# A change to a kernel

A Trainium2 kernel in raw Bass. Each change is traced through the code before it is run; then its result is given, and at the end why.

## The inputs

From the reference program:

~~~python
kernel_name = 'mk_xattn_ffn_d1_seqx_r8_6ff82c'
~~~

The reference program's inputs, by name, type and shape:

~~~text
x: float32 [16, 256, 128]
ctx_1024: float32 [16, 1601, 128]
L0_xattn_wq: float32 [128, 128]
L0_xattn_bq: float32 [128]
L0_xattn_wk: float32 [128, 128]
L0_xattn_bk: float32 [128]
L0_xattn_wv: float32 [128, 128]
L0_xattn_bv: float32 [128]
L0_xattn_wo: float32 [128, 128]
L0_xattn_bo: float32 [128]
L0_ffn_gate_w: float32 [32, 128]
L0_ffn_gate_bias: float32 [32]
L0_ffn_w_gate: float32 [32, 64, 128]
L0_ffn_w_up: float32 [32, 64, 128]
L0_ffn_w_down: float32 [32, 128, 64]
L0_ffn_sh_gate: float32 [128, 128]
L0_ffn_sh_up: float32 [128, 128]
L0_ffn_sh_down: float32 [128, 128]
~~~

## The kernel

This version passes the check below. Parts that the changes do not touch are left out, as marked.

~~~python
from contextlib import ExitStack
import numpy as np
import concourse.bass as bass
from concourse import mybir
F32 = mybir.dt.float32
BF16 = mybir.dt.bfloat16
ALU = mybir.AluOpType
ACT = mybir.ActivationFunctionType
AX = mybir.AxisListType
P = 128
B, SQ, D = 16, 256, 128
SK = 1601
NH, DH = 16, 8
QB = SQ // P
NC = (SK + P - 1) // P
LAST = SK - (NC - 1) * P
PAIRS = NH // 2
NPAIR = B * PAIRS
# ... lines 19 to 21 left out
ROWS = NCOPY * DH
VW = 32
NE, NI, TOPK, TOPG, NG = 32, 64, 8, 4, 8
EPJ = P // NI
UNITS = NE // EPJ
TB = 512
TT = TB // P
NBLK = B * SQ // TB
EPS = 1e-5
SCALE = 2.5
QSCALE = float(1.0 / np.sqrt(np.float32(DH)))
BANK = 512
# ... lines 34 to 43 stand in the diff
    def __init__(self, eng, sem, base=0):
        self.eng, self.sem, self.base, self.n = eng, sem, base, 0
    def mark(self, ins):
        ins.then_inc(self.sem, 1)
        self.n += 1
    def wait(self):
        self.eng.wait_ge(self.sem, self.base + self.n)
    def wait_apart(self, passed):
        self.wait()
        self.eng.sem_inc(passed, 1)
def project(nc, io, ke, qe, ve, kx, qx, qm):
    with ExitStack() as ctx:
        sb = lambda name, shape, dt=F32: ctx.enter_context(nc.sbuf_tensor(name, shape, dt))
        sem = lambda name: ctx.enter_context(nc.semaphore(name))
        two = lambda name: [sem(f"{name}{s}") for s in range(2)]
        wq, wk, wv = sb("wq", [P, D]), sb("wk", [P, D]), sb("wv", [P, D])
        bqk = sb("bqk", [P, 3])
        bv = sb("bv", [P, D])
        ident = sb("ident1", [P, P])
        eps = sb("eps1", [P, 1])
        ctxt = sb("ctxt", [P, 2, SK])
        xin = sb("xin", [P, 2, QB, D])
        kr = sb("kr", [P, 2, SK])
        kp = sb("kp", [P, 2, 3, SK], BF16)
        qf, qr = sb("qf", [P, 2, SQ]), sb("qr", [P, 2, SQ])
# ... lines 69 to 73 left out
        ps = ctx.enter_context(nc.psum_tensor("ps1", [P, 8 * BANK], F32))
# ... lines 75 to 77 left out
        t_ps = ps[:, 7 * BANK:7 * BANK + SQ]
        const_in, const_ready = sem("const_in"), sem("const_ready")
        ctx_in, x_in = two("ctx_in"), two("x_in")
        stored = two("stored")
        k_done, k_high, k_rest = sem("k_done"), sem("k_high"), sem("k_rest")
        k_middle, k_split, q_split = sem("k_middle"), sem("k_split"), sem("q_split")
        v_done, v_ready = sem("v_done"), sem("v_ready")
        var_ready, std_ready = sem("var_ready"), sem("std_ready")
        x_normed, x_turned, xt_ready = sem("x_normed"), sem("x_turned"), sem("xt_ready")
        q_done, q_whole, q_high = sem("q_done"), sem("q_whole"), sem("q_high")
        q_rest, q_middle = sem("q_rest"), sem("q_middle")
        dve_step, passed = sem("dve_step1"), sem("passed1")
# ... lines 90 to 95 left out
        def _(pool):
            for s in range(2):
                pool.sem_inc(stored[s], 16)
# ... lines 99 to 111 left out
        def _(sp):
            xs = io["x"].rearrange("b (t p) d -> b p t d", p=P)
            def load_x(n, s):
                sp.dma_start(xin[:, s], xs[bass.ds(n, 1)].rearrange("a p t d -> p (a t) d")).then_inc(x_in[s], 16)
            def load_ctx(n, s):
                sp.dma_start(ctxt[:, s], io["ctxT"][bass.ds(n, 1)].rearrange("a c k -> (a c) k")).then_inc(ctx_in[s], 16)
            load_x(0, 0)
            sp.dma_start(wk[:], io["wkT"]).then_inc(const_in, 16)
# ... lines 120 to 126 left out
            def batch(i, s, last=False):
# ... lines 128 to 138 left out
                for c, part in enumerate(COPIES_Q):
                    sp.dma_start(qe[bass.ds(b, 1), :, c].rearrange("a r q -> (a r) q"), qp[:, s, part]).then_inc(stored[s], 16)
                sp.wait_ge(k_split, b + 1)
                for c, part in enumerate(COPIES_K):
                    sp.dma_start(ke[bass.ds(b, 1), :, c].rearrange("a r k -> (a r) k"), kp[:, s, part]).then_inc(stored[s], 16)
# ... lines 144 to 148 left out
            for s in range(2):
                sp.wait_ge(stored[s], STORES * B // 2 + 16)
        @block.tensor
        def _(pe):
            pe.wait_ge(const_in, CONSTS)
            pe.sem_inc(v_done, 1)
            with pe.Fori(0, B // 2) as i:
                for s in range(2):
# ... lines 157 to 159 left out
                    for a in range(0, SK, BANK):
                        w = min(BANK, SK - a)
                        last = nc.tensor.matmul(k_ps[:, a:a + w], wk[:], ctxt[:, s, a:a + w], start=True, stop=True)
                    last.then_inc(k_done, 1)
                    for g, chunks in enumerate(GROUPS):
                        pe.wait_ge(v_ready, NG4 * n + g + 1)
                        for c in chunks:
                            w = min(P, SK - c * P)
                            last = nc.tensor.matmul(v_ps[g % 2][0:w, c % 4], ctxt[:, s, c * P:c * P + w], wv[:], start=True, stop=True)
                        last.then_inc(v_done, 1)
                        if g == 0:
                            pe.wait_ge(x_normed, n + 1)
                            for t in range(QB):
                                last = nc.tensor.transpose(t_ps[:, t * P:(t + 1) * P], xn[:, s, t], ident[:])
                            last.then_inc(x_turned, 1)
# ... lines 175 to 179 left out
        def _(act):
            act.wait_ge(const_in, CONSTS)
            act.wait_ge(const_ready, 7)
            act.sem_inc(q_whole, 1)
# ... lines 184 to 188 left out
            def batch(i, s, last=False):
# ... lines 190 to 194 left out
                nc.scalar.copy(xt[:, s], t_ps).then_inc(xt_ready, 1)
                act.wait_ge(k_rest, n + 2)
                nc.scalar.copy(kp[:, s, 1], kr[:, s]).then_inc(k_middle, 1)
# ... lines 198 to 202 left out
                nc.scalar.copy(qp[:, s, 0], qf[:, s]).then_inc(q_high, 1)
                act.wait_ge(q_rest, n + 1)
                nc.scalar.copy(qp[:, s, 1], qr[:, s]).then_inc(q_middle, 1)
# ... lines 206 to 212 left out
        def _(dve):
            dve.sem_inc(k_rest, 1)
            dve.sem_inc(v_ready, 2)
            PER = QB + 1
            step = Steps(dve, dve_step)
            def norm_a(n, s, uses):
# ... lines 219 to 222 left out
                step.wait_apart(passed)
                for t in range(QB):
                    last = nc.vector.bn_aggr(mv[:, s, t], st[:, s, t])
                last.then_inc(var_ready, 1)
            def norm_b(n, s):
                dve.wait_ge(std_ready, n + 1)
                step.mark(nc.vector.reciprocal(rr[:, s], rs[:, s]))
                step.wait()
                for t in range(QB):
                    last = nc.vector.tensor_scalar(xn[:, s, t], xin[:, s, t], mv[:, s, t, 0:1], rr[:, s, t:t + 1], ALU.subtract, ALU.mult)
                last.then_inc(x_normed, 1)
            def values(n, s, g):
# ... lines 235 to 237 left out
                for h in range(2):
                    out = vs[0:w, s, :, chunks[0]:chunks[-1] + 1, 9 * h:9 * h + DH].rearrange("p n c d -> p c n d")
                    src = v_ps[g % 2][0:w, 0:len(chunks)].rearrange("p c (n h d) -> p c n h d", h=2, d=DH)[:, :, :, h]
                    bias = bv[0:w].rearrange("p (n h d) -> p n h d", h=2, d=DH)[:, :, h].unsqueeze(1).broadcast_to([w, len(chunks), PAIRS, DH])
                    ins = nc.vector.tensor_tensor(out, src, bias, ALU.add)
                ins.then_inc(v_ready, 1)
            def batch(i, s, last=False):
# ... lines 245 to 256 left out
                if not last:
# ... lines 258 to 262 left out
            for s in range(SLOTS):
# ... lines 264 to 268 left out
            with dve.Fori(0, B // 2 - 1) as i:
                for s in range(2):
                    batch(i, s)
            for s in range(2):
                batch(B // 2 - 1, s, last=s == 1)
def attend(nc, io, ke, qe, ve, kx, qx, qm, att, wh, wl):
    with ExitStack() as ctx:
        sb = lambda name, shape, dt=F32: ctx.enter_context(nc.sbuf_tensor(name, shape, dt))
        sem = lambda name: ctx.enter_context(nc.semaphore(name))
# ... lines 278 to 316 stand in the diff
        def _(pool):
            nc.gpsimd.memset(w_all[:, 3 * ALL * P:], 0.0).then_inc(const_ready, 1)
            pool.wait_ge(const_in, 32)
            nc.gpsimd.tensor_copy(identb[:], ident[:]).then_inc(const_ready, 1)
            def split(i, t, step):
                n, _, _ = of(i, t)
                a = t % 2
                pool.wait_ge(neg_ready, n + 1)
                pool.sem_inc(passed, 1)
                step.mark(nc.gpsimd.tensor_copy(neg_parts[:, a, :, 0], neg[:, a]))
                step.wait()
                step.mark(nc.gpsimd.tensor_tensor(neg_rest[:, a], neg[:, a], neg_parts[:, a, :, 0], ALU.subtract))
                step.wait_apart(passed)
                step.mark(nc.gpsimd.tensor_copy(neg_parts[:, a, :, 1], neg_rest[:, a]))
                step.wait()
                nc.gpsimd.tensor_tensor(neg_parts[:, a, :, 2], neg_rest[:, a], neg_parts[:, a, :, 1], ALU.subtract).then_inc(neg_split, 1)
# ... lines 333 to 344 stand in the diff
                        step.mark(nc.gpsimd.tensor_copy(wh[:, at], w_all[:, at]))
                    if t == 1:
                        step.wait()
# ... lines 348 to 354 stand in the diff
            sp.dma_start(ident[:], io["ident"]).then_inc(const_in, 16)
            sp.dma_start(pick[:], io["pick"]).then_inc(const_in, 16)
            kep = ke.rearrange("b (n h r) c k -> (b n) h (r c) k", h=2, r=DH)
            qep = qe.rearrange("b (n h r) c q -> (b n) h (r c) q", h=2, r=DH)
            vep = ve.rearrange("b n p w -> (b n) p w")
            def load(i, t):
                n, s, uses = of(i, t)
                at = bass.ds(n, 1)
                sp.wait_ge(pair_done[s], uses + 1)
                for h in range(2):
                    rows, cols = slice(64 * h, 64 * h + ROWS), slice(SQ * h, SQ * h + SQ)
                    sp.dma_start(qm[s][rows, cols], qep[at, h].rearrange("a r q -> (a r) q")).then_inc(loaded[s], 16)
# ... lines 367 to 375 stand in the diff
            for t in range(3):
                load(0, t)
# ... lines 378 to 392 stand in the diff
            for s in range(SLOTS):
                pe.sem_inc(pair_done[s], 1)
            pe.wait_ge(const_in, 32)
            pe.wait_ge(const_ready, 3)
# ... lines 397 to 422 stand in the diff
                w = P if c < NC - 1 else LAST
                nc.tensor.matmul(s_ps[bank][0:w, :], kx[s][:, c * P:c * P + w], qx[s][:, :], start=True, stop=True).then_inc(scored, 1)
            def weigh(i, t, k):
                n, s, uses = of(i, t)
                g, h = k // 2, k % 2
                if k == 0:
                    pe.wait_ge(evacuated, n + 1)
# ... lines 430 to 436 stand in the diff
                if k == WEIGHS - 1:
# ... lines 438 to 454 stand in the diff
                        c += 1
                    elif what == "M":
                        if ahead:
# ... lines 458 to 522 stand in the diff
                                        AX.X, ALU.max).then_inc(max_reduced, 1)
            def negate(i, t):
# ... lines 525 to 546 stand in the diff
                for u in range(MU):
# ... lines 548 to 561 stand in the diff
        sem = lambda name: ctx.enter_context(nc.semaphore(name))
        ident = sb("ident3", [P, P])
        identb = sb("identb3", [P, P], BF16)
        wo, gw = sb("wo", [P, D]), sb("gw", [P, NE])
        bo, gb = sb("bo", [P, D]), sb("gb", [P, NE])
        eps = sb("eps3", [P, 1])
        wg, wu = sb("wg", [P, UNITS + 1, P]), sb("wu", [P, UNITS + 1, P])
        wd = sb("wd", [P, UNITS + 1, D])
        spread_f = sb("spread_f", [3 * NE, UNITS, P])
        spread = sb("spread", [3 * NE, UNITS, P], BF16)
        x1 = [sb(f"x1{s}", [P, TT, D]) for s in range(2)]
# ... lines 573 to 579 stand in the diff
        biased, masked, left = sb("biased", [P, TT, NE]), sb("masked", [P, TT, NE]), sb("left", [P, TT, NE])
        hi, lo = sb("hi", [P, TT * NG, 2]), sb("lo", [P, TT * NG, 2])
        top, second = sb("top", [P, TT * NG]), sb("second", [P, TT * NG])
        gscore, gleft = sb("gscore", [P, TT, NG]), sb("gleft", [P, TT, NG])
        best = sb("best", [P, TT, 8])
        total = sb("total", [P, TT])
        cw, cr = sb("cw", [P, TT, NE]), sb("cr", [P, TT, NE])
        cp = sb("cp", [P, TT, 3, NE], BF16)
        sg = [sb(f"sg{n}", [P, TB]) for n in range(2)]
        gu = [sb(f"gu{n}", [P, TB]) for n in range(2)]
        hid = [sb(f"hid{n}", [P, TB]) for n in range(2)]
        y = sb("y", [P, TT, D])
        ps = ctx.enter_context(nc.psum_tensor("ps3", [P, 8 * BANK], F32))
        bank = lambda n: ps[:, n * BANK:(n + 1) * BANK]
        g_ps, u_ps, c_ps = [bank(0), bank(1)], [bank(2), bank(3)], [bank(4), bank(5)]
        y_ps = bank(6).rearrange("p (t d) -> p t d", t=TT)
        z_ps = bank(7)
        z_tiles = z_ps.rearrange("p (t d) -> p t d", t=TT)
        z_bf = z_ps.bitcast(BF16)[0:3 * NE, 0:TB]
        const_in, const_ready = sem("const_in3"), sem("const_ready3")
        x_in, ob_ready = sem("x_in3"), sem("ob_ready")
        pe_stage, act_stage, dve_stage = sem("pe_stage"), sem("act_stage"), sem("dve_stage")
        gated, up, spreaded = sem("gated"), sem("up"), sem("spreaded")
        silued, multiplied, hidden = sem("silued"), sem("multiplied"), sem("hidden")
        y_done, y_ready, y_stored = sem("y_done"), sem("y_ready"), sem("y_stored")
# ... lines 605 to 611 stand in the diff
            for k in range(ALL):
                prepare(0, 0, k)
            with eng.Fori(0, NBLK // 2 - 1) as i:
                for s in range(2):
                    expert_block(2 * i + s, s, lambda k: prepare(2 * i + s + 1, 1 - s, k))
            expert_block(NBLK - 2, 0, lambda k: prepare(NBLK - 1, 1, k))
            expert_block(NBLK - 1, 1, lambda k: None)
        @block.gpsimd
        def _(pool):
            nc.gpsimd.memset(eps[:], EPS).then_inc(const_ready, 1)
            pool.wait_ge(const_in, 16 * CONSTS)
# ... lines 623 to 632 stand in the diff
                pool.sem_inc(gathers, 1)
                gather(n)
        @block.sync
        def _(sp):
            xt = io["x"].rearrange("b (t p) d -> p (b t) d", p=P)
            ot_ = out.rearrange("b (t p) d -> p (b t) d", p=P)
            for t, name in ((ident, "ident"), (wo, "woT"), (gw, "gate_wT"), (spread_f, "spread")):
# ... lines 640 to 643 left out
            for t, name, shared in ((wg, "w_gateT", "sh_gateT"), (wu, "w_upT", "sh_upT"), (wd, "w_downT", "sh_downT")):
                sp.dma_start(t[:, 0:UNITS], io[name].rearrange("p (j n) -> p j n", n=P)).then_inc(const_in, 16)
                sp.dma_start(t[:, UNITS], io[shared]).then_inc(const_in, 16)
            def store(n):
                sp.wait_ge(y_ready, n + 2)
                sp.dma_start(ot_[:, bass.ds(TT * n, TT)], y[:]).then_inc(y_stored, 16)
            with sp.Fori(0, NBLK - 1) as n:
                sp.wait_ge(dve_stage, DVE_ST * n + 1)
                sp.dma_start(xin[:], xt[:, bass.ds(TT * n + TT, TT)]).then_inc(x_in, 16)
                store(n)
            store(NBLK - 1)
            sp.wait_ge(y_stored, 16 * NBLK + 16)
        @block.tensor
        def _(pe):
# ... lines 658 to 669 stand in the diff
                    pe.wait_ge(dve_stage, DVE_ST * n + 3)
# ... lines 671 to 677 stand in the diff
                    pe.wait_ge(dve_stage, DVE_ST * n + 4)
                    for t in range(TT):
                        last = nc.tensor.transpose(z_bf[:, t * P:(t + 1) * P], cp[:, t].rearrange("p c e -> p (c e)"), identb[:])
                else:
                    return
                last.then_inc(pe_stage, 1)
            def down(n, j):
                if j == 0:
                    pe.wait_ge(y_ready, n + 1)
                if j < UNITS:
                    pe.wait_ge(hidden, UNITS * n + j + 3)
                else:
                    pe.wait_ge(multiplied, ALL * n + j + 2)
                act_in = hid[j % 2] if j < UNITS else gu[j % 2]
                for t in range(TT):
                    last = nc.tensor.matmul(y_ps[:, t], act_in[:, t * P:(t + 1) * P], wd[:, j],
                                            start=j == 0 and t == 0, stop=j == ALL - 1, skip_group_check=True)
                if j == ALL - 1:
                    last.then_inc(y_done, 1)
            def expert_block(n, s, stage):
                for j in range(ALL):
                    if j == 0:
                        pe.wait_ge(act_stage, ACT_ST * (n + 1))
# ... lines 701 to 706 left out
                    if j < UNITS:
                        pe.wait_ge(hidden, UNITS * n + j + 1)
                        nc.tensor.matmul(c_ps[a], spread[:, j], ct[s][:], start=True, stop=True).then_inc(spreaded, 1)
                    if j:
                        down(n, j - 1)
                    stage(j)
                down(n, ALL - 1)
            blocks(pe, prepare, expert_block)
        @block.scalar
# ... lines 716 to 735 stand in the diff
                ins.then_inc(act_stage, 1)
            def expert_block(n, s, stage):
                for j in range(ALL):
                    m = ALL * n + j
# ... lines 740 to 743 left out
            act.sem_inc(silued, 1)
            blocks(act, prepare, expert_block)
        @block.vector
        def _(dve):
            dve.wait_ge(const_in, 16 * CONSTS)
            step = Steps(dve, dve_step)
            def prepare(n, s, k):
                    flat = lambda t: t[:].rearrange("p t e -> p (t e)")
# ... lines 752 to 758 stand in the diff
                    elif k == 4:
                        step.wait()
                        for t in range(TT):
                            step.mark(nc.vector.bn_stats(st[:, t], x1[s][:, t]))
                        step.wait_apart(passed)
                        for t in range(TT):
# ... lines 765 to 778 stand in the diff
                        step.wait()
                        step.mark(nc.vector.tensor_tensor(biased[:], score[:], gb[:].unsqueeze(1).broadcast_to([P, TT, NE]), ALU.add))
                        step.wait()
                        four = flat(biased).rearrange("p (g a b) -> p g a b", a=2, b=2)
                        step.mark(nc.vector.tensor_tensor(hi[:], four[:, :, :, 0], four[:, :, :, 1], ALU.max))
                        step.mark(nc.vector.tensor_tensor(lo[:], four[:, :, :, 0], four[:, :, :, 1], ALU.min))
                        step.wait()
                        step.mark(nc.vector.tensor_tensor(top[:], hi[:, :, 0], hi[:, :, 1], ALU.max))
                        step.mark(nc.vector.tensor_tensor(second[:], hi[:, :, 0], hi[:, :, 1], ALU.min))
                        step.mark(nc.vector.tensor_tensor(lo[:, :, 0], lo[:, :, 0], lo[:, :, 1], ALU.max))
                        step.wait()
                        step.mark(nc.vector.tensor_tensor(second[:], second[:], lo[:, :, 0], ALU.max))
                        step.wait()
                        step.mark(nc.vector.tensor_tensor(flat(gscore), top[:], second[:], ALU.add))
                    elif k == 12:
                        step.wait_apart(passed)
                        for t in range(TT):
                            step.mark(nc.vector.max(best[:, t], gscore[:, t]))
                        step.wait()
                        step.mark(nc.vector.memset(best[:, :, TOPG:8], UNMATCHED))
                        step.wait_apart(passed)
                        for t in range(TT):
                            step.mark(nc.vector.match_replace(gleft[:, t], best[:, t], gscore[:, t], REPLACED))
                        step.wait()
                        step.mark(nc.vector.tensor_tensor(gleft[:], gleft[:], gscore[:], ALU.is_lt))
                        step.wait()
# ... lines 805 to 807 left out
                        step.wait_apart(passed)
                        for t in range(TT):
                            step.mark(nc.vector.max(best[:, t], masked[:, t]))
                    elif k == 13:
                        step.wait_apart(passed)
                        for t in range(TT):
                            step.mark(nc.vector.match_replace(left[:, t], best[:, t], masked[:, t], REPLACED))
                        step.wait()
                        step.mark(nc.vector.tensor_tensor(left[:], left[:], masked[:], ALU.is_lt))
                        step.wait()
                        step.mark(nc.vector.tensor_tensor(cw[:], score[:], left[:], ALU.mult))
                        step.wait()
                        step.mark(nc.vector.tensor_reduce(total[:], cw[:], AX.X, ALU.add))
                        step.wait()
                        step.mark(nc.vector.tensor_scalar(total[:], total[:], 1e-20, None, ALU.add))
                        step.wait()
                        step.mark(nc.vector.reciprocal(total[:], total[:]))
                        step.wait()
                        step.mark(nc.vector.scalar_tensor_tensor(cw[:], cw[:], SCALE, total[:].unsqueeze(2).broadcast_to([P, TT, NE]), ALU.mult, ALU.mult))
                        step.wait()
                        step.mark(nc.vector.tensor_copy(cp[:, :, 0], cw[:]))
                        step.wait()
                        step.mark(nc.vector.tensor_tensor(cr[:], cw[:], cp[:, :, 0], ALU.subtract))
                        step.wait()
                        step.mark(nc.vector.tensor_copy(cp[:, :, 1], cr[:]))
                        step.wait()
                        nc.vector.tensor_tensor(cp[:, :, 2], cr[:], cp[:, :, 1], ALU.subtract).then_inc(dve_stage, 1)
                        assert step.n == STEPS
            def expert_block(n, s, stage):
                for j in range(ALL):
# ... lines 838 to 840 left out
                    nc.vector.tensor_tensor(gu[a][:], sg[a][:], u_ps[a], ALU.mult).then_inc(multiplied, 1)
                    if j < UNITS:
                        dve.wait_ge(multiplied, m + 2)
                        dve.wait_ge(spreaded, UNITS * n + j + 1)
                        nc.vector.tensor_tensor(hid[a][:], gu[a][:], c_ps[a], ALU.mult).then_inc(hidden, 1)
# ... lines 846 to 849 left out
            dve.sem_inc(multiplied, 1)
            dve.sem_inc(hidden, 2)
            dve.sem_inc(y_ready, 1)
            dve.sem_inc(y_stored, 16)
            blocks(dve, prepare, expert_block)
INPUTS = {
    "x": (B, SQ, D), "ctxT": (B, D, SK), "wqT": (D, D), "wkT": (D, D), "wvT": (D, D), "woT": (D, D),
# ... lines 857 to 863 stand in the diff
    qe = nc.dram_tensor("q_parts", (B, P, NCOPY, SQ), BF16).ap()
# ... lines 865 to 871 stand in the diff
            kx, qx, qm = slots("kx", SK), slots("qx", 2 * SQ), slots("qm", 2 * SQ)
            project(nc, io, ke, qe, ve, kx, qx, qm)
# ... lines 874 to 883 stand in the diff
            if (r % NE) % EPJ == m // NI:
                spread[r, (r % NE) // EPJ, m] = 1
    return {"ident": np.eye(P, dtype=np.float32), "pick": pick, "spread": spread}
def kernel(x, ctx_1024, L0_xattn_wq, L0_xattn_bq, L0_xattn_wk, L0_xattn_bk, L0_xattn_wv, L0_xattn_bv,
           L0_xattn_wo, L0_xattn_bo, L0_ffn_gate_w, L0_ffn_gate_bias, L0_ffn_w_gate, L0_ffn_w_up,
           L0_ffn_w_down, L0_ffn_sh_gate, L0_ffn_sh_up, L0_ffn_sh_down):
    import concourse.bacc as bacc
    from concourse.bass_utils import run_bass_kernel_spmd
# ... lines 892 to 898 stand in the diff
        "w_downT": host(L0_ffn_w_down).transpose(0, 2, 1).reshape(UNITS, P, D).transpose(1, 0, 2).reshape(P, UNITS * D),
        "sh_gateT": host(L0_ffn_sh_gate).T, "sh_upT": host(L0_ffn_sh_up).T, "sh_downT": host(L0_ffn_sh_down).T,
        **constants(),
    }
    nc = bacc.Bacc("TRN2", target_bir_lowering=False, num_devices=1)
    arrays, io = {}, {}
    for name, shape in INPUTS.items():
        a = np.ascontiguousarray(given[name])
        assert a.shape == shape, (name, a.shape)
        arrays[f"in_{name}"] = a
        io[name] = nc.dram_tensor(f"in_{name}", shape, mybir.dt.from_np(a.dtype), kind="ExternalInput").ap()
    out = nc.dram_tensor("out", (B, SQ, D), F32, kind="ExternalOutput").ap()
# ... lines 911 to 913 left out
~~~

## The check

Each version is built for the chip and then run in the instruction-level simulator with its race detector on. The run must end, and the outputs must be finite and agree with the reference within bounds. A version can fail by a data race, a semaphore race, a deadlock, NaN or inf, wrong values, a read of memory that it has not written, or a refusal by the build. The simulator fills memory that was never written with NaN and refuses most reads of bytes that still belong to an earlier tile. The race detector takes semaphore waits and drains, with what follows from them, as order. Queue order serves between TensorE's matmuls and transposes, except in the row-tile case below; on another engine it does not order a compute instruction's write after an earlier compute instruction's read, whatever the distance. It also counts as data races, when nothing orders them, two engines on one PSUM bank and 32-partition quadrant, reads included; two matmuls from different row tiles of one tiling mode into one bank and quadrant; and two Pool instructions in which different Q7 cores both read or both write the same 16 partitions, the cores being counted from each operand's start partition. A wait on an engine's compute instruction covers its earlier compute instructions. Most reads of SBUF or PSUM bytes last written under another tensor's name are refused, padding included.

## Change 1, to the kernel above

~~~diff
--- before.py
+++ after.py
@@ -34,10 +34,11 @@
 REPLACED = -3.3e38
 UNMATCHED = -3.0e38
 SLOTS = 4
+CT = P // VW
 KEYS_OF = ((0, 401), (401, 400), (801, 400), (1201, 400))
 QUARTERS = len(KEYS_OF)
 ALL = UNITS + 1
-PIECES = NPAIR // SLOTS - 1
+PIECES = B - 1
 PIECE = -(-3 * ALL * P // PIECES)
 F32R = mybir.dt.float32r
 class Steps:
@@ -278,39 +279,42 @@
         slots = lambda name: [sem(f"{name}{s}") for s in range(SLOTS)]
         ident = sb("ident2", [P, P])
         identb = sb("identb2", [P, P], BF16)
-        pick = sb("pick", [P, 2 * (DH + 1)])
+        pick = sb("pick", [P, 2, 4, VW])
         vx = [sb(f"vx{s}", [P, NC * VW]) for s in range(SLOTS)]
         prob = [sb(f"prob{s}", [P, NC, 2 * SQ]) for s in range(2)]
         part_max = sb("part_max", [P, 2, 4, QUARTERS])
         neg, neg_rest = sb("neg", [P, 2, 4]), sb("neg_rest", [P, 2, 4])
         neg_parts = sb("neg_parts", [P, 2, 4, 3], BF16)
         neg_rows = [sb(f"neg_rows{s}", [3, 4 * P], BF16) for s in range(2)]
-        ev = [sb(f"ev{s}", [P, 2 * SQ]) for s in range(2)]
-        rsum = sb("rsum", [P, 2, 4])
+        ev = [sb(f"ev{s}", [P, 2 * SQ]) for s in range(PAIRS)]
+        inverse = sb("inverse", [P, SQ])
         w_all = sb("w_all", [P, PIECES * PIECE])
         ps = ctx.enter_context(nc.psum_tensor("ps2", [P, 8 * BANK], F32))
         s_ps = [ps[:, n * BANK:(n + 1) * BANK] for n in range(3)]
         m_ps = [ps[:, n * BANK:(n + 1) * BANK] for n in range(3, 6)]
         o_ps = ps[:, 6 * BANK:7 * BANK]
-        w_ps = ps[:, 7 * BANK:7 * BANK + 4 * (DH + 1)]
-        t_ps = ps[:, 7 * BANK + 128:7 * BANK + 128 + 4 * P // 2].bitcast(BF16)[0:3]
+        w_ps = ps[:, 7 * BANK:8 * BANK]
+        t_ps = [s_ps[n][:, 0:2 * P].bitcast(BF16)[0:3] for n in range(3)]
         const_in, const_ready = sem("const_in2"), sem("const_ready2")
         w_in = sem("w_in")
         loaded, pair_done, neg_stored = slots("loaded"), slots("pair_done"), slots("neg_stored")
         max_scored, max_reduced = sem("max_scored"), sem("max_reduced")
         neg_ready, neg_split = sem("neg_ready"), sem("neg_split")
-        neg_turned, neg_copied = sem("neg_turned"), sem("neg_copied")
         scored, exped = sem("scored"), sem("exped")
         evacuated, picked, normalised = sem("evacuated"), sem("picked"), sem("normalised")
-        pool_step, dve_step, passed = sem("pool_step2"), sem("dve_step2"), sem("passed2")
+        inverted, pool_step, passed = sem("inverted"), sem("pool_step2"), sem("passed2")
         block = ctx.enter_context(nc.Block())
         MU = 4 * QUARTERS
-        BODY = SLOTS * NC
-        LOOPS = NPAIR // SLOTS - 1
+        TURN = 7
+        USES = NC + 1
+        BODY = PAIRS * USES
+        LOOPS = B - 1
         EVAC = 1
         WEIGHS = 2 * (NC // 4) + 1
         def of(i, t):
-            return SLOTS * i + t, t % SLOTS, i + t // SLOTS
+            return PAIRS * i + t, t % SLOTS, PAIRS // SLOTS * i + t // SLOTS
+        def use(c):
+            return c + (c >= TURN)
         def ring(x, body):
             return x % 3, x - 3 if x >= 3 else max(y for y in range(body) if y % 3 == x) - body
         @block.gpsimd
@@ -333,12 +337,12 @@
             first = Steps(pool, pool_step)
             split(0, 0, first)
             split(0, 1, first)
-            PER = 3 * SLOTS + 1
+            PER = 3 * PAIRS + 1
             pool.wait_ge(w_in, 16 * 6)
             pool.wait_ge(const_ready, 3)
             with pool.Fori(0, LOOPS) as i:
                 step = Steps(pool, pool_step, 6 + PER * i)
-                for t in range(SLOTS):
+                for t in range(PAIRS):
                     split(i, t + 2, step)
                     if t == 0:
                         at = bass.ds(i * PIECE, PIECE)
@@ -348,7 +352,7 @@
                         nc.gpsimd.tensor_tensor(wl[:, at], w_all[:, at], wh[:, at].bitcast(F32), ALU.subtract)
             i = LOOPS
             step = Steps(pool, pool_step, 6 + PER * i)
-            for t in range(SLOTS - 2):
+            for t in range(PAIRS - 2):
                 split(i, t + 2, step)
         @block.sync
         def _(sp):
@@ -367,9 +371,12 @@
                     sp.dma_start(kx[s][rows, :], kep[at, h].rearrange("a r k -> (a r) k")).then_inc(loaded[s], 16)
                     sp.dma_start(qx[s][rows, cols], qep[at, h].rearrange("a r q -> (a r) q")).then_inc(loaded[s], 16)
                 sp.dma_start(vx[s][:], vep[at].rearrange("a p w -> (a p) w")).then_inc(loaded[s], 16)
-            def store_neg(i, t):
+            def store_neg(i, t, first=False):
                 n, s, uses = of(i, t)
-                sp.wait_ge(neg_copied, n + 1)
+                if first:
+                    sp.wait_ge(exped, 3)
+                else:
+                    sp.wait_ge(exped, USES * (n - 1) + TURN + 1 + 3)
                 for h in range(2):
                     sp.dma_start(qx[s][64 * h + ROWS:64 * h + ROWS + 3, SQ * h:SQ * h + SQ],
                                  neg_rows[t % 2][:, SQ * h:SQ * h + SQ]).then_inc(neg_stored[s], 16)
@@ -378,15 +385,15 @@
             for k, (name, shared) in enumerate((("w_gateT", "sh_gateT"), ("w_upT", "sh_upT"), ("w_downT", "sh_downT"))):
                 sp.dma_start(w_all[:, k * ALL * P:(k * ALL + UNITS) * P], io[name]).then_inc(w_in, 16)
                 sp.dma_start(w_all[:, (k * ALL + UNITS) * P:(k + 1) * ALL * P], io[shared]).then_inc(w_in, 16)
-            store_neg(0, 0)
+            store_neg(0, 0, first=True)
             with sp.Fori(0, LOOPS) as i:
-                for t in range(SLOTS):
+                for t in range(PAIRS):
                     load(i, t + 3)
                     store_neg(i, t + 1)
             i = LOOPS
-            load(i, 3)
-            store_neg(i, 1)
-            for t in range(1, SLOTS - 1):
+            for t in range(PAIRS - 1):
+                if t + 3 < PAIRS:
+                    load(i, t + 3)
                 store_neg(i, t + 1)
         @block.tensor
         def _(pe):
@@ -397,26 +404,30 @@
             def max_unit(i, t, u, prologue=False):
                 n, s, uses = of(i, t)
                 x = MU * (t if prologue else t - 2) + u
-                bank, before = ring(x + (MU * (SLOTS - 2) if prologue else 0), MU * SLOTS)
+                bank, before = ring(x + (MU * (PAIRS - 2) if prologue else 0), MU * PAIRS)
                 if u == 0:
                     pe.wait_ge(loaded[s], 16 * 7 * (uses + 1))
                 if not prologue:
-                    pe.wait_ge(max_reduced, 2 * MU + MU * SLOTS * i + before + 1)
+                    pe.wait_ge(max_reduced, 2 * MU + MU * PAIRS * i + before + 1)
                 elif x >= 3:
                     pe.wait_ge(max_reduced, x - 2)
                 a, w = KEYS_OF[u % QUARTERS]
                 q = u // QUARTERS
                 nc.tensor.matmul(m_ps[bank][:, 0:w], qm[s][:, q * P:(q + 1) * P], kx[s][:, a:a + w],
                                  start=True, stop=True).then_inc(max_scored, 1)
-            def turn_neg(i, t):
+            def turn_neg(i, t, first=False, none=False):
                 n, _, _ = of(i, t)
-                pe.wait_ge(neg_split, n + 1)
+                bank, before = ring(USES * (t - 1) + TURN, BODY) if not first else (0, None)
+                if not first:
+                    pe.wait_ge(exped, BODY * i + before + 1 + 3)
+                if not none:
+                    pe.wait_ge(neg_split, n + 1)
                 for u in range(4):
-                    last = nc.tensor.transpose(t_ps[:, u * P:(u + 1) * P], neg_parts[:, t % 2, u], identb[:])
-                last.then_inc(neg_turned, 1)
+                    last = nc.tensor.transpose(t_ps[bank][:, u * P:(u + 1) * P], neg_parts[:, t % 2, u], identb[:])
+                last.then_inc(scored, 1)
             def score(i, t, c):
                 n, s, uses = of(i, t)
-                bank, before = ring(NC * t + c, BODY)
+                bank, before = ring(USES * t + use(c), BODY)
                 if c == 0:
                     pe.wait_ge(neg_stored[s], 16 * 2 * (uses + 1))
                 pe.wait_ge(exped, BODY * i + before + 1 + 3)
@@ -430,7 +441,7 @@
                 for j in range(4):
                     c = min(4 * g + j, NC - 1)
                     if h == 0 and (c < NC - 1 or j == 0):
-                        pe.wait_ge(exped, BODY * i + NC * t + c + 1 + 3)
+                        pe.wait_ge(exped, BODY * i + USES * t + use(c) + 1 + 3)
                     w, cols = (P, slice(SQ * h, SQ * h + SQ)) if c < NC - 1 else (LAST, slice(j * P, (j + 1) * P))
                     last = nc.tensor.matmul(o_ps[32 * j:32 * j + VW, cols], vx[s][0:w, c * VW:(c + 1) * VW], prob[t % 2][0:w, c, cols],
                                             start=k == 0, stop=c == NC - 1, skip_group_check=True)
@@ -438,17 +449,20 @@
                     last.then_inc(pair_done[s], 1)
             def pick_out(i, t):
                 n, _, _ = of(i, t)
-                pe.wait_ge(evacuated, n + 1)
-                pe.wait_ge(normalised, n + 1)
-                for u in range(4):
-                    h = u // 2
-                    last = nc.tensor.matmul(w_ps[:, u * (DH + 1):(u + 1) * (DH + 1)], ev[(t - 1) % 2][:, u * P:(u + 1) * P],
-                                            pick[:, h * (DH + 1):(h + 1) * (DH + 1)], start=True, stop=True)
-                last.then_inc(picked, 1)
+                half, ones, h = 1 - t // CT % 2, t % CT // 2, t % 2
+                if t % CT == 0:
+                    pe.wait_ge(evacuated, n + 1)
+                if t == CT:
+                    pe.wait_ge(normalised, i + 1)
+                for j in range(CT):
+                    last = nc.tensor.matmul(w_ps[VW * j:VW * (j + 1), ones * SQ:(ones + 1) * SQ],
+                                            pick[:, ones, 2 * half + h], ev[CT * half + j][:, h * SQ:(h + 1) * SQ],
+                                            start=t == CT, stop=t % PAIRS == CT - 1, skip_group_check=True)
+                if t % CT == CT - 1:
+                    last.then_inc(picked, 1)
             ORDER = "SMSMSMMSMOSMSWMSMTMSWMSMSWMSMMSWMSMWWW"
             def pair(i, t, turn=True, ahead=True):
-                n, _, _ = of(i, t)
-                c = u = g = 0
+                c = u = k = 0
                 for what in ORDER:
                     if what == "S":
                         score(i, t, c)
@@ -458,65 +472,73 @@
                             max_unit(i, t + 2, u)
                         u += 1
                     elif what == "W":
-                        weigh(i, t, g)
-                        g += 1
+                        weigh(i, t, k)
+                        k += 1
                     elif what == "O":
-                        pe.wait_ge(neg_copied, n + 1)
                         pick_out(i, t)
-                    elif turn:
-                        pe.wait_ge(normalised, n + 2)
-                        turn_neg(i, t + 1)
-                assert (c, u, g) == (NC, MU, WEIGHS)
+                    else:
+                        assert c == TURN
+                        turn_neg(i, t + 1, none=not turn)
+                assert (c, u, k) == (NC, MU, WEIGHS)
             for t in range(2):
                 for u in range(MU):
                     max_unit(0, t, u, prologue=True)
-            turn_neg(0, 0)
+            turn_neg(0, 0, first=True)
             with pe.Fori(0, LOOPS) as i:
-                for t in range(SLOTS):
+                for t in range(PAIRS):
                     pair(i, t)
             i = LOOPS
-            for t in range(SLOTS):
-                pair(i, t, turn=t + 1 < SLOTS, ahead=t + 2 < SLOTS)
-            pick_out(i, SLOTS)
+            for t in range(PAIRS):
+                pair(i, t, turn=t + 1 < PAIRS, ahead=t + 2 < PAIRS)
+            for t in range(CT):
+                pick_out(i, PAIRS + t)
         @block.scalar
         def _(act):
             act.wait_ge(const_ready, 3)
-            act.sem_inc(exped, 3)
-            def copy_neg(i, t):
+            act.sem_inc(exped, 2)
+            def copy_neg(i, t, first=False):
                 n, _, _ = of(i, t)
-                act.wait_ge(neg_turned, n + 1)
-                nc.scalar.copy(neg_rows[t % 2][:], t_ps).then_inc(neg_copied, 1)
+                act.wait_ge(scored, 1 if first else USES * (n - 1) + TURN + 2)
+                bank, _ = ring(USES * (t - 1) + TURN, BODY) if not first else (0, None)
+                nc.scalar.copy(neg_rows[t % 2][:], t_ps[bank]).then_inc(exped, 1)
             def evacuate(i, t):
                 _, s, uses = of(i, t - 1)
                 act.wait_ge(pair_done[s], uses + 2)
-                nc.scalar.copy(ev[(t - 1) % 2][:], o_ps).then_inc(evacuated, 1)
-            def pair(i, t, turn=True):
+                if t == 1:
+                    act.wait_ge(picked, 2 * i + 1)
+                if t == CT + 1:
+                    act.wait_ge(picked, 2 * i + 2)
+                nc.scalar.copy(ev[(t - 1) % PAIRS][:], o_ps).then_inc(evacuated, 1)
+            def pair(i, t):
                 n, s, uses = of(i, t)
                 for c in range(NC):
                     if c == EVAC:
                         evacuate(i, t)
-                    act.wait_ge(scored, NC * n + c + 1)
+                    if c == TURN:
+                        copy_neg(i, t + 1)
+                    act.wait_ge(scored, USES * n + use(c) + 2)
                     w = P if c < NC - 1 else LAST
-                    bank, _ = ring(NC * t + c, BODY)
+                    bank, _ = ring(USES * t + use(c), BODY)
                     nc.scalar.activation(prob[t % 2][0:w, c], s_ps[bank][0:w, :], ACT.Exp).then_inc(exped, 1)
-                    if c == 6 and turn:
-                        copy_neg(i, t + 1)
-            copy_neg(0, 0)
+            copy_neg(0, 0, first=True)
             with act.Fori(0, LOOPS) as i:
-                for t in range(SLOTS):
+                for t in range(PAIRS):
                     pair(i, t)
             i = LOOPS
-            for t in range(SLOTS):
-                pair(i, t, turn=t + 1 < SLOTS)
-            evacuate(i, SLOTS)
+            for t in range(PAIRS):
+                pair(i, t)
+            evacuate(i, PAIRS)
         @block.vector
         def _(dve):
-            dve.sem_inc(normalised, 1)
+            dve.sem_inc(picked, 1)
+            for t in range(CT, PAIRS - 1):
+                nc.vector.memset(ev[t][:], 1.0)
+            nc.vector.memset(w_ps, 1.0)
             nc.vector.memset(o_ps, 1.0).then_inc(const_ready, 1)
             def reduce_unit(i, t, u, prologue=False):
                 n, _, _ = of(i, t)
-                x = MU * (t + SLOTS - 2 if prologue else t - 2) + u
-                bank, _ = ring(x, MU * SLOTS)
+                x = MU * (t + PAIRS - 2 if prologue else t - 2) + u
+                bank, _ = ring(x, MU * PAIRS)
                 q, k = u // QUARTERS, u % QUARTERS
                 dve.wait_ge(max_scored, MU * n + u + 1)
                 nc.vector.tensor_reduce(part_max[:, t % 2, q, k:k + 1], m_ps[bank][:, 0:KEYS_OF[k][1]],
@@ -525,22 +547,23 @@
                 n, _, _ = of(i, t)
                 dve.wait_ge(max_reduced, MU * (n + 1))
                 nc.vector.tensor_reduce(neg[:, t % 2], part_max[:, t % 2], AX.X, ALU.max, negate=True).then_inc(neg_ready, 1)
-            def normalise(i, t, step):
-                n, _, _ = of(i, t)
-                dve.wait_ge(picked, n + 1)
-                out = w_ps.rearrange("p (u r) -> p u r", u=4)
-                step.mark(nc.vector.reciprocal(rsum[:, t % 2].unsqueeze(2), out[:, :, DH:DH + 1]))
-                step.wait()
-                to = att[:, bass.ds(n, 1)].rearrange("p a b (h d) -> p (a h) b d", h=2)
-                nc.vector.tensor_tensor(to, out[:, :, 0:DH].rearrange("p (h b) d -> p h b d", h=2),
-                                        rsum[:, t % 2].rearrange("p (h b) -> p h b", h=2).unsqueeze(3).broadcast_to([P, 2, QB, DH]),
-                                        ALU.mult).then_inc(normalised, 1)
-            def pair(i, t, step, ahead=True):
+            def invert(i, k):
+                if k == 0:
+                    dve.wait_ge(picked, 2 * i + 2)
+                cols = slice(k * SQ // 4, (k + 1) * SQ // 4)
+                nc.vector.reciprocal(inverse[:, cols], w_ps[:, SQ:2 * SQ][:, cols]).then_inc(inverted, 1)
+            def normalise(i):
+                dve.wait_ge(inverted, 4 * i + 4)
+                nc.vector.tensor_tensor(att[:, bass.ds(i, 1)].rearrange("p a q -> p (a q)"),
+                                        w_ps[:, 0:SQ], inverse[:], ALU.mult).then_inc(normalised, 1)
+            def pair(i, t, ahead=True):
                 for u in range(MU):
                     if ahead:
                         reduce_unit(i, t + 2, u)
-                    if u == 4:
-                        normalise(i, t, step)
+                    if t == CT - 1 and u >= MU // 2 and u % 2 == 0:
+                        invert(i, (u - MU // 2) // 2)
+                if t == CT - 1:
+                    normalise(i)
                 if ahead:
                     negate(i, t + 2)
             for t in range(2):
@@ -548,14 +571,14 @@
                     reduce_unit(0, t, u, prologue=True)
                 negate(0, t)
             with dve.Fori(0, LOOPS) as i:
-                step = Steps(dve, dve_step, SLOTS * i)
-                for t in range(SLOTS):
-                    pair(i, t, step)
+                for t in range(PAIRS):
+                    pair(i, t)
             i = LOOPS
-            step = Steps(dve, dve_step, SLOTS * i)
-            for t in range(SLOTS):
-                pair(i, t, step, ahead=t + 2 < SLOTS)
-            normalise(i, SLOTS, step)
+            for t in range(PAIRS):
+                pair(i, t, ahead=t + 2 < PAIRS)
+            for k in range(4):
+                invert(i + 1, k)
+            normalise(i + 1)
 def mix(nc, io, att, out):
     with ExitStack() as ctx:
         sb = lambda name, shape, dt=F32: ctx.enter_context(nc.sbuf_tensor(name, shape, dt))
@@ -573,7 +596,7 @@
         ht = [sb(f"ht{s}", [P, TB]) for s in range(2)]
         ct = [sb(f"ct{s}", [3 * NE, TB], BF16) for s in range(2)]
         xin = sb("xin3", [P, TT, D])
-        ob, ot = sb("ob", [P, TT, D]), sb("ot", [P, TB])
+        ot = sb("ot", [P, TB])
         st, mv, rs = sb("st3", [P, TT, 6]), sb("mv3", [P, TT, 2]), sb("rs3", [P, TT])
         hn = sb("hn", [P, TT, D])
         score = sb("score", [P, TT, NE])
@@ -605,7 +628,7 @@
         dve_step, passed, gathers = sem("dve_step3"), sem("passed3"), sem("gathers")
         block = ctx.enter_context(nc.Block())
         ALL = UNITS + 1
-        PE_ST, ACT_ST, DVE_ST = 5, 5, 4
+        PE_ST, ACT_ST, DVE_ST = 4, 4, 4
         CONSTS = 12
         STEPS = 44
         def blocks(eng, prepare, expert_block):
@@ -623,10 +646,8 @@
             nc.gpsimd.tensor_copy(identb[:], ident[:]).then_inc(const_ready, 1)
             nc.gpsimd.tensor_copy(spread[:], spread_f[:]).then_inc(const_ready, 1)
             def gather(n):
-                for b2 in range(TT // QB):
-                    src = att[:, bass.ds(1 + n * (PAIRS * TT // QB) + b2 * PAIRS, PAIRS)].rearrange("p a b c -> p b a c")
-                    ins = nc.gpsimd.tensor_copy(ob[:, b2 * QB:(b2 + 1) * QB].rearrange("p b (a c) -> p b a c", a=PAIRS), src)
-                ins.then_inc(ob_ready, 1)
+                nc.gpsimd.tensor_copy(ot[:].rearrange("p (b q) -> p b q", q=SQ),
+                                      att[:, bass.ds(1 + n * (TB // SQ), TB // SQ)]).then_inc(ob_ready, 1)
             gather(0)
             with pool.Fori(1, NBLK) as n:
                 pool.wait_ge(pe_stage, PE_ST * n - PE_ST + 1)
@@ -658,12 +679,8 @@
             pe.wait_ge(const_in, 16 * CONSTS)
             pe.wait_ge(const_ready, 3)
             def prepare(n, s, k):
-                if k == 0:
+                if k == 2:
                     pe.wait_ge(ob_ready, n + 1)
-                    for t in range(TT):
-                        last = nc.tensor.transpose(z_tiles[:, t], ob[:, t], ident[:])
-                elif k == 2:
-                    pe.wait_ge(act_stage, ACT_ST * n + 1)
                     for t in range(TT):
                         last = nc.tensor.matmul(z_tiles[:, t], ot[:, t * P:(t + 1) * P], wo[:], start=True, stop=True)
                 elif k == 7:
@@ -671,7 +688,7 @@
                     for t in range(TT):
                         last = nc.tensor.transpose(z_tiles[:, t], hn[:, t], ident[:])
                 elif k == 9:
-                    pe.wait_ge(act_stage, ACT_ST * n + 3)
+                    pe.wait_ge(act_stage, ACT_ST * n + 2)
                     for t in range(TT):
                         last = nc.tensor.matmul(z_ps[:, t * NE:(t + 1) * NE], ht[s][:, t * P:(t + 1) * P], gw[:], start=True, stop=True)
                 elif k == 14:
@@ -716,20 +733,17 @@
         def _(act):
             act.wait_ge(const_ready, 3)
             def prepare(n, s, k):
-                if k == 1:
-                    act.wait_ge(pe_stage, PE_ST * n + 1)
-                    ins = nc.scalar.copy(ot[:], z_ps)
-                elif k == 5:
+                if k == 5:
                     act.wait_ge(dve_stage, DVE_ST * n + 2)
                     ins = nc.scalar.activation(rs[:], mv[:, :, 1], ACT.Sqrt, bias=eps[:])
                 elif k == 8:
-                    act.wait_ge(pe_stage, PE_ST * n + 3)
+                    act.wait_ge(pe_stage, PE_ST * n + 2)
                     ins = nc.scalar.copy(ht[s][:], z_ps)
                 elif k == 10:
-                    act.wait_ge(pe_stage, PE_ST * n + 4)
+                    act.wait_ge(pe_stage, PE_ST * n + 3)
                     ins = nc.scalar.activation(score[:].rearrange("p t e -> p (t e)"), z_ps[:, 0:TT * NE], ACT.Exp, scale=-1.0)
                 elif k == 15:
-                    act.wait_ge(pe_stage, PE_ST * n + 5)
+                    act.wait_ge(pe_stage, PE_ST * n + 4)
                     ins = nc.scalar.copy(ct[s][:], z_bf)
                 else:
                     return
@@ -752,7 +766,7 @@
                     if k == 3:
                         step.base, step.n = STEPS * n, 0
                         dve.wait_ge(x_in, 16 * (n + 1))
-                        dve.wait_ge(pe_stage, PE_ST * n + 2)
+                        dve.wait_ge(pe_stage, PE_ST * n + 1)
                         nc.vector.tensor_tensor(x1[s][:], z_tiles, xin[:], ALU.add).then_inc(dve_stage, 1)
                         dve.wait_ge(dve_stage, DVE_ST * n + 1)
                         step.mark(nc.vector.tensor_tensor(x1[s][:], x1[s][:], bo[:].unsqueeze(1).broadcast_to([P, TT, D]), ALU.add))
@@ -765,14 +779,14 @@
                             last = nc.vector.bn_aggr(mv[:, t], st[:, t])
                         last.then_inc(dve_stage, 1)
                     elif k == 6:
-                        dve.wait_ge(act_stage, ACT_ST * n + 2)
+                        dve.wait_ge(act_stage, ACT_ST * n + 1)
                         step.mark(nc.vector.reciprocal(rs[:], rs[:]))
                         step.wait()
                         for t in range(TT):
                             last = nc.vector.tensor_scalar(hn[:, t], x1[s][:, t], mv[:, t, 0:1], rs[:, t:t + 1], ALU.subtract, ALU.mult)
                         last.then_inc(dve_stage, 1)
                     elif k == 11:
-                        dve.wait_ge(act_stage, ACT_ST * n + 4)
+                        dve.wait_ge(act_stage, ACT_ST * n + 3)
                         step.mark(nc.vector.tensor_scalar(score[:], score[:], 1.0, None, ALU.add))
                         step.wait()
                         step.mark(nc.vector.reciprocal(score[:], score[:]))
@@ -857,7 +871,7 @@
     "bq": (D,), "bk": (D,), "bv": (D,), "bo": (D,), "gate_wT": (D, NE), "gate_bias": (NE,),
     "w_gateT": (D, NE * NI), "w_upT": (D, NE * NI), "w_downT": (P, UNITS * D),
     "sh_gateT": (D, P), "sh_upT": (D, P), "sh_downT": (P, D),
-    "ident": (P, P), "pick": (P, 2 * (DH + 1)), "spread": (3 * NE, UNITS, P),
+    "ident": (P, P), "pick": (P, 2, 4, VW), "spread": (3 * NE, UNITS, P),
 }
 def build(nc, io, out):
     ke = nc.dram_tensor("k_parts", (B, P, NCOPY, SK), BF16).ap()
@@ -865,7 +879,7 @@
     ve = nc.dram_tensor("v_pairs", (B, PAIRS, P, NC * VW), F32).ap()
     with ExitStack() as ctx:
         sb = lambda name, shape, dt=F32: ctx.enter_context(nc.sbuf_tensor(name, shape, dt))
-        att = sb("att", [P, NPAIR + 1, QB, 2 * DH])
+        att = sb("att", [P, B + 1, SQ])
         wh, wl = sb("wh", [P, PIECES * PIECE], F32R), sb("wl", [P, PIECES * PIECE], F32R)
         with ExitStack() as operands:
             slots = lambda name, width: [operands.enter_context(nc.sbuf_tensor(f"{name}{s}", [P, width], BF16)) for s in range(SLOTS)]
@@ -874,10 +888,13 @@
             attend(nc, io, ke, qe, ve, kx, qx, qm, att, wh, wl)
         mix(nc, io, att, out)
 def constants():
-    pick = np.zeros((P, 2 * (DH + 1)), np.float32)
-    for tile in range(P // VW):
-        for c in range(2 * (DH + 1)):
-            pick[VW * tile + c, c] = 1
+    pick = np.zeros((P, 2, 4, VW), np.float32)
+    for tile in range(CT):
+        for half in range(2):
+            for h in range(2):
+                for d in range(DH):
+                    pick[VW * tile + (DH + 1) * h + d, 0, 2 * half + h, 2 * DH * half + DH * h + d] = 1
+                    pick[VW * tile + (DH + 1) * h + DH, 1, 2 * half + h, 2 * DH * half + DH * h + d] = 1
     spread = np.zeros((3 * NE, UNITS, P), np.float32)
     for r in range(3 * NE):
         for m in range(P):
@@ -892,7 +909,7 @@
     host = lambda a: np.asarray(a)
     given = {
         "x": host(x), "ctxT": host(ctx_1024).transpose(0, 2, 1),
-        "wqT": host(L0_xattn_wq).T, "wkT": host(L0_xattn_wk).T, "wvT": host(L0_xattn_wv).T, "woT": host(L0_xattn_wo).T,
+        "wqT": host(L0_xattn_wq).T, "wkT": host(L0_xattn_wk).T, "wvT": host(L0_xattn_wv).T, "woT": host(L0_xattn_wo).T.reshape(2, CT, 2 * DH, D).transpose(1, 0, 2, 3).reshape(D, D),
         "bq": host(L0_xattn_bq), "bk": host(L0_xattn_bk), "bv": host(L0_xattn_bv), "bo": host(L0_xattn_bo),
         "gate_wT": host(L0_ffn_gate_w).T, "gate_bias": host(L0_ffn_gate_bias),
         "w_gateT": host(L0_ffn_w_gate).reshape(NE * NI, D).T, "w_upT": host(L0_ffn_w_up).reshape(NE * NI, D).T,
~~~

### Trace

1. The diff, in order.
 - `CT = 4`; `PIECES = B - 1 = 15`, so PIECE = ceil(6528/15) = 436 and `w_all` is 6540 wide.
 - `attend` buffers: `pick` is [P,2,4,32], there are eight `ev`, and `inverse` is new. `w_ps` is the whole of bank 7, and `t_ps` moves into the three score banks.
 - `neg_turned` and `neg_copied` go; `scored` and `exped` count 14 uses per pair, and `inverted` is new.
 - Loops have eight pairs per trip: LOOPS = 15, BODY = 112.
 - `store_neg`, `turn_neg`, `pick_out`, `evacuate`, `invert` and `normalise` get new waits.
 - `mix`: `ob` and one transpose/copy stage go; stages become 4/4/4; `gather` writes `ot`.
 - `att` is [P,17,256]; on the host, `pick` is rebuilt and `woT` rows are permuted.

2. Score ring: do the shared counts hold? ACT adds 2 and the first `copy_neg` makes `exped` 3. Use x ends at 112i+x+4 and its `scored` is 112i+x+2. `ring` gives before = -1, -3, -2 for x = 0, 1, 2. So x=0 waits 112i+3, which on trip 0 is the first `copy_neg` on bank 0, and later is use 111, also bank 0. x=1 waits 112i+1 (use 109) and x=2 waits 112i+2 (use 110). A middle one, x=21 (t=1, TURN), waits for use 18. ORDER has seven S before T, so `assert c == TURN` holds; S, M and W total 13, 16 and 7. ACT does c=0..6, the copy, then c=7..12, the same order. Closed by `USES * n + use(c) + 2`.

3. Negated maxima. `store_neg` for n waits 14(n-1)+11, the completion of use 14(n-1)+7, and the first waits 3. Can `neg_rows[t % 2]` be overwritten while a DMA reads it? The copy in pair n replaces rows stored for n-1; PE's first score of n-1 waited `neg_stored`, and ACT waited on that score. Closed. `neg_parts` of n+2 is split only after maxima that PE issues after the transpose of n, so `max_scored` covers it. The last `none=True` transpose reads initialised old parts and is never stored.

4. Slots. `uses = 2i + t//4` equals n//4. Load n=10 waits `pair_done[2]` >= 3, reached after n=2 and n=6. `evacuate(i, 0)` uses t-1=-1: slot 3, uses 2i-1, wait 2i+1; at i=0 the initial 1 meets it and the copied bank holds the ones of `memset(o_ps, 1.0)`. The last waits 33, reached after n=127.

5. `ev` and `picked`. DVE adds 1; trip i brings 2i+2 at t=3 and 2i+3 at t=7. `ev[0]` is rewritten at t=1 after 2i+1, the previous t=7; `ev[4]` at t=5 after 2i+2. Picks at t=4..7 read `ev[0..3]`, evacuated by t=4; picks at t=0..3 read `ev[4..7]`, evacuated by t=0. The final `pick_out(15, 8)` waits `evacuated` 129, the tail evacuation. The final `invert(16, 0)` waits 34, reached at t=11. All meet.

6. Bank 7 between PE and DVE. DVE reads after `picked` 2i+2; PE's next write at t=4 waits `normalised` i+1. `inverse` is rewritten only after a pick behind that wait, so the write-after-read is ordered. Does DVE waiting in pair 3 deadlock? `O` needs only M units 0..4 issued, and DVE reaches u=8 first. No cycle.

7. Steady accumulation in `w_ps`. At t=4 the four `start=True` matmuls go to four different quadrants, so each clears only its own bits over the bank. Column half 0:256 is overwritten at t=4 and added to at t=5; 256:512 is overwritten at t=6 and added to at t=7; t=0..3 of the next trip add the other 16 rows. Half 0 fills rows 0..15 of each 32 and half 1 fills 16..31, so every denominator is present.

8. The first trip has no such start: picks t=0..3 at i=0 all have `start=False`, on a bank filled by `nc.vector.memset(w_ps, 1.0)`. Do they add to the ones or overwrite them? The Trainium skill (PSUM) says a VectorE write neither sets nor clears written-bits, and a matmul without first_mm overwrites where the bit is clear. `project` last used bank 7 for `t_ps = ps[:, 7 * BANK:7 * BANK + SQ]`, two fp32 transposes of 128 columns over all partitions. With a start flag each clears the whole bank's bits and sets only its own columns. The printed part of `project` shows no matmul in columns 256:512 of that bank: K takes 1601 columns and V another pair of banks. The lines placing k, v and q are left out. Those columns then arrive with clear bits.

9. What does the overwrite leave? At i=0, t=2 uses `pick[:, 1, 2]`, nonzero only in output columns 16..23; t=3 uses `pick[:, 1, 3]`, columns 24..31. Inputs are ones in `ev[4..7]`, so rows 16..31 of each 32 become positive, but rows 0..15 receive an exact 0 at t=2 and another 0 at t=3. The preloaded 1.0 is gone there. `invert(0, k)` then takes `nc.vector.reciprocal` of 0 over `w_ps[:, SQ:2 * SQ]`, which is infinite. `normalise(0)` multiplies it by numerator rows 0..15; those are 0 where their bits were clear, giving NaN, or inf from a kept 1.0.

10. Does the bad value reach an output? `att[:, 0]` is the dump row, and `gather` starts at `1 + n * (TB // SQ)`, so no. It is still an inf or NaN on the way. If the bits were set instead, the rows hold 1.0 and all is finite; that depends on the transposes' start flag, whose default is not printed.

11. Layout. Row 32j+16·half+8h+d is feature 16(4·half+j)+8h+d; the `reshape(2, CT, 2 * DH, D).transpose(1, 0, 2, 3)` matches it. `normalise(16)` writes the last of 17 rows.

12. `mix` stages. PE counts its stages at k=2, 7, 9, 14, ACT at 5, 8, 10, 15 and DVE at 3, 4, 6, 13: four each. ACT waits 4n+2, +3, +4; PE at k=9 waits 4n+2 (k=8); DVE waits 4n+1 and 4n+3. `ot` is rewritten after `PE_ST * n - PE_ST + 1`, the previous k=2 matmul. z bank reuse at k=2 follows `ACT_ST * (n + 1)` in the preceding block. Closed.

13. Space in `attend`: `ev` 16384, `att` 17408, `wh`/`wl` 52320, `w_all` 26160, `prob` 53248, operand slots about 27700, the rest under 6 KiB: about 199 KB of about 212,800 bytes. It fits.

14. Weighing. Synchronisation, ring counts, layout and space close. One fault stands: the first denominators depend on written-bits left by `project`, and by the PSUM rules they are clear, so the 1.0 seed is lost and the reciprocal of 0 follows on every schedule. The forecast is a non-finite value in the first normalisation, with some doubt over the transposes' flag and the dump row being unread.

Verdict before the run: it produces NaN or inf (chance of passing: 45 in 100).

### Result

The version produced NaN or inf.

~~~text
NonfiniteError: inverse has 16384 nonfinite elements, 50%
~~~

## Trying a fix

Step 9 found this fault: `inverse` is 128 by 256, 32768 elements, and the message's 16384 are rows 0..15 of each 32. The loop's early picks cannot carry a start flag, so a repair must put nonzero denominators there by matmul before the loop.

~~~diff
--- before.py
+++ after.py
@@ -485,4 +485,8 @@
                     max_unit(0, t, u, prologue=True)
             turn_neg(0, 0, first=True)
+            for h in range(2):
+                for j in range(CT):
+                    nc.tensor.matmul(w_ps[VW * j:VW * (j + 1), SQ:2 * SQ], pick[:, 1, h], ev[CT][:, 0:SQ],
+                                     start=h == 0, stop=h == 1, skip_group_check=True)
             with pe.Fori(0, LOOPS) as i:
                 for t in range(PAIRS):
~~~

Each quadrant's first matmul clears its bits and sets them on columns 256:512; rows 0..15 become 4, and the picks add 0 there and 4 to rows 16..31. `const_ready` 3 orders the memsets first, and `ev[4]` is rewritten only behind `picked` 2i+2. No semaphore count changes. Numerators stay finite in the unread row. What remains is a later fault in the steady trips or `mix` that the early stop hid; the counts there close, so passing is likely. Chance of passing: 86 in 100.

The patched version passed the check.

The pass confirms that starting columns 256:512 by matmul removes the non-finite `inverse`. It does not show what left the bits clear, and the patched version was not run on a chip. The patch cures the fault and gives up no part of the change; it adds eight matmuls. The "must" before the patch is too strong: leaving out the first trip's `invert(0, k)` calls together with `normalise(0)`, with their semaphore counts kept, would also serve, since the row they write is never read. That the bad elements are rows 0..15 is inferred, since the message gives only a count.

## Why change 1 failed

The Trainium skill (PSUM) gives the deciding rule: VectorE writes never set written-bits, and a matmul without the start flag overwrites where the bit is clear.

Before the change every pick ran with `start=True, stop=True`, so no bank state was carried and the ones copied from `o_ps` gave nonzero sums.

By the printed code a chip's result is unharmed: the bad row goes to `att[:, 0]`, `gather` starts at row 1, `inverse` is rewritten, and t=4 restarts the bank.

The trace in hindsight. Steps 8 and 9 decided it, and both hold. Step 8 rested on left-out lines for the k, v and q banks, and step 10 left open the transposes' start flag. The result settles that the bits in columns 256:512 were clear, since set bits would have kept the denominators finite; it does not show whether `project`'s transposes or the simulator's initial state left them so. Step 10's point that the dump row stays unread agrees with the printed `gather`. The trace named no second fault, and the pass of the patched version shows none behind the first.

To carry over. When a change carries a PSUM accumulation over loop trips, check the first trip's matmuls without a start flag: a nonzero VectorE seed is lost wherever the written-bit is clear and added to wherever it is set. Where a later read needs the seed to hold, put it there with a starting matmul.
